# A change to a kernel

A Trainium2 kernel in raw Bass. Each change is traced through the code before it is run; then its result is given, and at the end why.

## The inputs

The reference program's inputs, by name, type and shape:

~~~text
x: float32 [4, 512, 128]
ctx_1024: float32 [4, 77, 128]
L0_ffn_gate_w: float32 [128, 8]
L0_ffn_bias: float32 [8]
L0_ffn_up_w: float32 [8, 128, 512]
L0_ffn_up_b: float32 [8, 512]
L0_ffn_down_w: float32 [8, 512, 128]
L0_ffn_down_b: float32 [8, 128]
L0_ffn_sw_up: float32 [128, 512]
L0_ffn_sb_up: float32 [512]
L0_ffn_sw_down: float32 [512, 128]
L0_ffn_sb_down: float32 [128]
~~~

## The kernel

This version passes the check below. Parts that the changes do not touch are left out, as marked.

~~~python
from contextlib import ExitStack
import concourse.bass as bass
from concourse import mybir
F32 = mybir.dt.float32
F16 = mybir.dt.float16
U32 = mybir.dt.uint32
ALU = mybir.AluOpType
ACT = mybir.ActivationFunctionType
AX_X = mybir.AxisListType.X
P = 128
B, S, H = 4, 512, 128
SMALL = 77
TILES = B * S // P
TPB = S // P
BLOCKS = 16
W = S // BLOCKS
STEPS = SMALL + BLOCKS - 1
LANES = B * BLOCKS
DIST_BOUNDS = 0, 8, 24, 48, STEPS
MASK_BOUNDS = 0, 24, 48, 66, 76, 84
MASK_STEPS = max(b - a for a, b in zip(MASK_BOUNDS, MASK_BOUNDS[1:]))
PATH_BOUNDS = STEPS, 64, 36, 8, 0
PAIRS = 2 * (W + 1)
PAD = BLOCKS - 1
PITCH = B * S
DRAM_ROWS = SMALL + 2 * PAD + (B - 1) * BLOCKS
BIG = 1e30
EPS = 1e-5
E, TOP = 8, 2
I = 4 * H
NCH = I // P
SLOTS = 2
HALVES = 2
ET = 2 * P
PARTS = ET // P
TILES_EACH = B * S // ET
EXPERT_TILES = -(-((TOP * B * S + E * (ET - 1)) // ET) // SLOTS) * SLOTS
ROUNDS = EXPERT_TILES // SLOTS
WSCALE = 256.0
OUT_SCALE = 0.1
def build(nc, x, ctx_in, gate_w, gate_b, up_w, up_b, down_w, down_b, sw_up, sb_up, sw_down, sb_down, out):
    with ExitStack() as stack:
        def sb(name, shape, dt=F32):
            return stack.enter_context(nc.sbuf_tensor(name, shape, dt))
        def sem(name):
            return stack.enter_context(nc.semaphore(name))
        banks = [stack.enter_context(nc.psum_tensor(f"bank{i}", [P, 512], F32)) for i in range(8)]
        arena_a = sb("arena_a", [P, STEPS * (W + 1)])
        arena_b = sb("arena_b", [P, (STEPS + 1) * (W + 1)])
        arena_c = sb("arena_c", [P, STEPS * (W + 1)])
# ... lines 51 to 55 left out
        arena_g = sb("arena_g", [P, (STEPS + 1) * PAIRS])
# ... lines 57 to 65 left out
        x_sb = sb("x_sb", [P, TILES, H])
# ... lines 67 to 69 left out
        eps = sb("eps", [P, 1])
        stats = sb("stats", [P, TILES, 6])
        mv = sb("mv", [P, TILES, 2])
        sd = sb("sd", [P, TILES])
        rstd = sb("rstd", [P, TILES])
        row_and_place = sb("row_and_place", [P, TILES, H + 1])
        y = row_and_place[:, :, 0:H]
        yT = arena_f[:, 0:B * S].rearrange("p (b s) -> p b s", s=S)
        ysqT = arena_f[:, B * S:2 * B * S].rearrange("p (b s) -> p b s", s=S)
# ... lines 79 to 83 left out
        x2 = sb("x2", [P, TILES, H])
# ... lines 85 to 103 left out
        top = sb("top", [P, TOP, TILES])
# ... lines 105 to 107 left out
        pick = sb("pick", [P, TOP, TILES, E])
        picked = sb("picked", [P, TILES, E], F16)
        denom = sb("denom", [P, TILES])
        weight = sb("weight", [P, TOP, TILES])
        part = sb("part", [P, TOP, TILES, E])
        gates = sb("gates", [P, TILES, E + 1])
        before = sb("before", [P, P], F16)
# ... lines 115 to 132 left out
        yT_hi = arena_a[:, 0:TILES * P // 2].bitcast(F16)
        yT_lo = arena_a[:, TILES * P // 2:TILES * P].bitcast(F16)
        by_token = arena_b[:, 0:TILES * H], arena_c[:, 0:TILES * H]
        acc = arena_d[:, 0:TILES * H]
        gatesT = ysqT[0:E + 1, :, :].rearrange("e b s -> e (b s)")
        def within(arena, start, shape, dt=F32):
            n = 1
            for m in shape:
                n *= m
            n = n // 2 if dt == F16 else n
            view = arena[:, start:start + n]
            view = view.bitcast(F16) if dt == F16 else view
            names = " ".join("abc"[:len(shape)])
            sizes = dict(zip("abc", shape))
            return view.rearrange(f"p ({names}) -> p {names}", **sizes), start + n
        x_flat = x_sb[:].rearrange("p n d -> p (n d)")
        total, at = within(x_flat, 0, (2, TPB, H))
        result, at = within(x_flat, at, (2, TPB, H))
        hid, at = within(arena_f, 0, (SLOTS, HALVES, I * PARTS // HALVES))
        hid_hi, at = within(arena_d, TILES * H, (SLOTS, HALVES, I * PARTS // HALVES), F16)
        shared_hi, at = within(arena_d, at, (2, NCH, S), F16)
        y_row, at = within(arena_d, at, (SLOTS, PARTS, H))
        xT_hi, at = within(arena_d, at, (SLOTS, ET), F16)
        xT_lo, at = within(arena_a, TILES * P, (SLOTS, ET), F16)
        hid_lo, at = within(arena_g, 0, (SLOTS, HALVES, I * PARTS // HALVES), F16)
        shared_g, at = within(arena_g, at, (2, S))
        shared_lo, at = within(arena_g, at, (2, NCH, S), F16)
        x_row, at = within(arena_g, at, (SLOTS, PARTS, H + 1))
        row_and_place2, at = within(arena_c, 0, (TILES, H + 1))
        zeros = sb("zeros", [P, H])
        pad_place = sb("pad_place", [P, EXPERT_TILES * PARTS])
        result_place = sb("result_place", [P, EXPERT_TILES * PARTS], U32)
        peak = sb("peak", [P, B, TPB])
        peak_eps = sb("peak_eps", [P, B, TPB])
        inv_peak = sb("inv_peak", [P, B, TPB])
        dist_dram = nc.dram_tensor("dist_dram", (DRAM_ROWS, PITCH), F32, kind="Internal")
        path_dram = nc.dram_tensor("path_dram", (DRAM_ROWS, PITCH), F32, kind="Internal")
        sorted_dram = nc.dram_tensor("sorted_dram", (EXPERT_TILES * ET, H + 1), F32, kind="Internal")
        expert_dram = nc.dram_tensor("expert_dram", (TOP * B * S + EXPERT_TILES * ET, H), F32, kind="Internal")
        x_in = [sem(f"x_in{b}") for b in range(B)]
        ctx_ld = sem("ctx_ld")
# ... lines 174 to 208 left out
        added_in_psum = sem("added_in_psum")
        x2_ready = sem("x2_ready")
# ... lines 211 to 218 left out
        stats2_ready = sem("stats2_ready")
        var2_ready = sem("var2_ready")
        sd2_ready = sem("sd2_ready")
        rstd2_ready = sem("rstd2_ready")
        y2_ready = sem("y2_ready")
        y2T_in_psum = sem("y2T_in_psum")
        y2T_hi_ready = sem("y2T_hi_ready")
        y2T_lo_ready = sem("y2T_lo_ready")
# ... lines 227 to 237 left out
        zeroed = sem("zeroed")
        scattered = sem("scattered")
        second_rows = sem("second_rows")
        place_kept = sem("place_kept")
# ... lines 242 to 244 left out
        xT_ready = sem("xT_ready")
        up_done = sem("up_done")
        gelu_done = sem("gelu_done")
# ... lines 248 to 250 left out
        y_row_ready = sem("y_row_ready")
# ... lines 252 to 256 left out
        s_down_done = sem("s_down_done")
        acc_ready = sem("acc_ready")
        by_token_in = [sem(f"by_token_in{b}") for b in range(B)]
        total_step = sem("total_step")
        tail = sem("tail")
        result_ready = sem("result_ready")
        out_done = [sem(f"out_done{i}") for i in range(2)]
        x_tiles = x.rearrange("b (n p) d -> b p n d", p=P)
        out_tiles = out.rearrange("b (n p) d -> b p n d", p=P)
        UP_BANK, XT_BANK, Y_BANK, S_UP_BANK, S_DOWN_BANK = 0, 4, 5, 6, 7
        S_UP_BANKS = 6, 3
        def batch_tiles(b):
            return slice(b * TPB, (b + 1) * TPB)
        def skewed(dram, s0, s1):
            return bass.AP(tensor=dram, offset=(PAD + s0 - (BLOCKS - 1)) * PITCH + B * S - W,
                           ap=[[PITCH - W, LANES], [PITCH, s1 - s0], [1, W]])
        def matrix_rows(dram, r0, r1, b0=0, b1=B):
            return bass.AP(tensor=dram, offset=(PAD + r0 + BLOCKS * b0) * PITCH + (B - 1 - b0) * S,
                           ap=[[PITCH, r1 - r0], [BLOCKS * PITCH - S, b1 - b0], [1, S]])
        def mask_views(s0, s1):
            odd, even = slice(2 * W + 1, 1, -2), slice(2 * W, 0, -2)
            return goes_on[:, s0:s1, odd], leaves[:, s0:s1, even], leaves[:, s0:s1, odd]
        block = stack.enter_context(nc.Block())
        @block.sync
        def _(sp):
            for b in range(B):
                sp.dma_start(x_sb[:, batch_tiles(b), :], x_tiles[b]).then_inc(x_in[b], 16)
            sp.wait_ge(big_ready, 1)
            for r0 in (-PAD, SMALL):
# ... lines 286 to 300 left out
            sp.dma_start(down_b_all[E:E + 1, :], sb_down.rearrange("(a d) -> a d", a=1)).then_inc(small_ld, 16)
            sp.wait_ge(ffn_const_ready, 1)
            pads = sorted_dram.ap().rearrange("(j p) d -> p j d", p=P)
            with nc.allow_non_contiguous_dma(reason="one number a row, while the warping runs"):
                sp.dma_start(pads[:, :, H:H + 1], pad_place[:].unsqueeze(2)).then_inc(zeroed, 16)
            sp.dma_start(pads[:, :, 0:H], zeros[:].unsqueeze(1).to_broadcast([P, EXPERT_TILES * PARTS, H])).then_inc(zeroed, 16)
            for e in range(E + 1):
                for m in range(2):
# ... lines 309 to 311 left out
                    if m == 0:
                        sp.dma_start(stage[:, 0, :], up_w[e] if e < E else sw_up).then_inc(stage_ld[0], 16)
                    else:
                        src = down_w[e] if e < E else sw_down
# ... lines 316 to 323 left out
            def load(j, k):
                rows = sorted_dram.ap()[bass.ds(j * ET, ET), :].rearrange("(n p) d -> p n d", p=P)
                sp.dma_start(x_row[:, k], rows).then_inc(x_row_in[k], 16)
            sp.wait_ge(scattered, 16 * TOP * TILES)
            for k in range(SLOTS):
                load(k, k)
# ... lines 330 to 348 left out
        def _(pool):
# ... lines 350 to 353 left out
            pool.affine_select(out=ident[:], in_=ident[:], compare_op=ALU.not_equal, fill=1.0, base=0,
                               pattern=[[-1, P]], channel_multiplier=1).then_inc(const_ready, 1)
            pool.memset(big[:], BIG).then_inc(big_ready, 1)
            pool.memset(best[:, :, 0], BIG)
# ... lines 358 to 360 left out
            for e in range(2):
                last = pool.affine_select(out=ends[:, e, :], in_=ends[:, e, :], compare_op=ALU.not_equal, fill=1.0,
                                          base=(e - 1) * (BLOCKS - 1), pattern=[[-BLOCKS, B]], channel_multiplier=1)
            last.then_inc(pads_ready, 1)
            pool.memset(goes_on[:, :, 2::2], 1.0)
            pool.memset(path[:, STEPS, :], 0.0)
# ... lines 367 to 376 left out
                      allow_small_or_imprecise_dtypes=True)
            pool.iota(row_and_place[:, :, H], pattern=[[P, TILES]], base=0, channel_multiplier=1,
                      allow_small_or_imprecise_dtypes=True)
            pool.iota(pad_place[:], pattern=[[P, EXPERT_TILES * PARTS]], base=TOP * B * S, channel_multiplier=1,
                      allow_small_or_imprecise_dtypes=True)
            pool.iota(tile_no[:], pattern=[[1, EXPERT_TILES]], base=0, channel_multiplier=0,
                      allow_small_or_imprecise_dtypes=True).then_inc(pool_step, 1)
            pool.wait_ge(pool_step, 3)
            pool.memset(carry_on[:, :, 0], 0.0)
            pool.affine_select(out=before[:], in_=before[:], compare_op=ALU.is_ge, fill=0.0, base=-1,
                               pattern=[[1, P]], channel_multiplier=-1).then_inc(ffn_const_ready, 1)
            pool.wait_ge(compared, 1)
            pool.memset(leaves[:, :, 0], 0.0)
            pool.memset(leaves[:, STEPS - 1, 1:2], 0.0).then_inc(marks_ready, 1)
            for k, (s0, s1) in enumerate(zip(MASK_BOUNDS, MASK_BOUNDS[1:])):
# ... lines 392 to 395 left out
                pool.wait_ge(compared, s1)
                pool.tensor_scalar(not_left, went_left, -1.0, 1.0, ALU.mult, ALU.add).then_inc(mask_ready, 1)
                pool.wait_ge(mask_ready, 3 * k + 1)
                pool.tensor_tensor(went_up, is_up[:, s0:s1], not_left, ALU.mult).then_inc(mask_ready, 1)
                pool.wait_ge(mask_ready, 3 * k + 2)
                pool.tensor_tensor(went_diag, not_left, went_up, ALU.subtract).then_inc(mask_ready, 1)
            pool.wait_ge(small_hi, 1)
            pool.tensor_tensor(gate_lo[:], gate_ld[:], gate_hi[:], ALU.subtract).then_inc(weights_ready, 1)
            for e in range(E + 1):
                cols = slice(e * I, (e + 1) * I)
                for m, (hi, lo) in enumerate(((up_hi, up_lo), (down_hi, down_lo))):
                    pool.wait_ge(halves_hi, 2 * e + m + 1)
                    pool.tensor_tensor(lo[:, cols], stage[:, m, :], hi[:, cols], ALU.subtract).then_inc(halves_lo, 1)
            pool.wait_ge(path_out, 16 * (len(PATH_BOUNDS) - 1))
            pool.iota(row_and_place2[:, :, H], pattern=[[P, TILES]], base=B * S, channel_multiplier=1,
                      allow_small_or_imprecise_dtypes=True).then_inc(second_rows, 1)
            for b in range(B):
                pool.wait_ge(y2_ready, b + 1)
                pool.tensor_copy(row_and_place2[:, batch_tiles(b), 0:H], y[:, batch_tiles(b), :]
                                 ).then_inc(second_rows, 1)
            pool.wait_ge(zeroed, 16 * 2)
            pool.wait_ge(slots_ready, 1)
            for k, src in enumerate((row_and_place, row_and_place2)):
# ... lines 419 to 424 left out
                    ).then_inc(scattered, 16)
            def keep_place(j):
                pool.wait_ge(x_row_in[j % SLOTS], 16 * (j // SLOTS + 1))
                pool.tensor_copy(result_place[:, j * PARTS:(j + 1) * PARTS], x_row[:, j % SLOTS, :, H]
                                 ).then_inc(place_kept, 1)
            ahead = 2 * SLOTS
            for j in range(ahead):
                keep_place(j)
            for j in range(EXPERT_TILES):
                if j + ahead < EXPERT_TILES:
                    keep_place(j + ahead)
                pool.wait_ge(place_kept, j + 1)
                pool.wait_ge(y_row_ready, j + 1)
                for n in range(PARTS):
                    place_of = result_place[:, j * PARTS + n:j * PARTS + n + 1]
                    pool.indirect_dma_start(
                        out=expert_dram.ap(), in_=y_row[:, j % SLOTS, n, :], in_offset=None,
                        out_offset=bass.IndirectOffsetOnAxis(ap=place_of, axis=0)
                    ).then_inc(y_row_out[j % SLOTS], 16)
        @block.scalar
        def _(act):
            act.dma_start(ctx_sb[:], ctx_in.rearrange("b i d -> i b d")).then_inc(ctx_ld, 16)
            act.wait_ge(ctx_ld, 16)
# ... lines 448 to 453 left out
            for b in range(B):
                t = batch_tiles(b)
                act.wait_ge(var_ready, b + 1)
                act.activation(sd[:, t], mv[:, t, 1], ACT.Sqrt, bias=eps[:]).then_inc(sd_ready, 1)
            for b in range(B):
                act.wait_ge(yT_in_psum, b + 1)
                act.activation(yT[:, b, :], banks[b][:], ACT.Copy).then_inc(yT_ready, 1)
                act.activation(ysqT[:, b, :], banks[b][:], ACT.Square).then_inc(yT_ready, 1)
            for b in range(B):
                act.wait_ge(d2_ready, b + 1)
                act.activation(dist[:, b, :], dist[:, b, :], ACT.Sqrt).then_inc(dist_ready, 1)
            act.wait_ge(small_ld, 16 * 6)
            act.mul(gate_ld[:], gate_ld[:], WSCALE).then_inc(scaled_ready, 1)
            act.wait_ge(biasT_in_psum, 1)
            act.activation(up_bias[:].rearrange("p e c -> p (e c)"), banks[0][:, 0:(E + 1) * NCH], ACT.Copy
                           ).then_inc(up_bias_ready, 1)
            act.wait_ge(scaled_ready, 1)
            act.activation(gate_hi[:], gate_ld[:], ACT.Copy).then_inc(small_hi, 1)
            for e in range(E + 1):
                cols = slice(e * I, (e + 1) * I)
                for m, hi in enumerate((up_hi, down_hi)):
                    n = 2 * e + m
                    act.wait_ge(stage_ld[m], 16 * (e + 1))
                    act.mul(stage[:, m, :], stage[:, m, :], WSCALE).then_inc(scaled_ready, 1)
                    act.wait_ge(scaled_ready, n + 2)
                    act.activation(hi[:, cols], stage[:, m, :], ACT.Copy).then_inc(halves_hi, 1)
            for s1, s0 in zip(PATH_BOUNDS, PATH_BOUNDS[1:]):
                act.wait_ge(path_ready, STEPS - s0)
                act.activation(path_cells[:, s0:s1, :], path[:, s0:s1, 2 * W:0:-2], ACT.Copy).then_inc(cells_ready, 1)
            for b in range(B):
                t = batch_tiles(b)
                act.wait_ge(var2_ready, b + 1)
                act.activation(sd[:, t], mv[:, t, 1], ACT.Sqrt, bias=eps[:]).then_inc(sd2_ready, 1)
            for b in range(B):
                act.wait_ge(y2T_in_psum, b + 1)
                act.activation(yT_hi[:, b * S:(b + 1) * S], banks[4 + b][:], ACT.Copy).then_inc(y2T_hi_ready, 1)
            act.wait_ge(logits_ready, 1)
            act.activation(score[:], logits[:], ACT.Sigmoid).then_inc(score_ready, 1)
            act.wait_ge(gatesT_in_psum, 1)
            for b in range(B):
                act.activation(gatesT[:, b * S:(b + 1) * S], banks[b][0:E + 1, :], ACT.Copy).then_inc(gatesT_ready, 1)
            def shared():
                for n in range(B * NCH):
                    act.wait_ge(s_up_done, n + 1)
                    if n >= 2:
                        act.wait_ge(s_hid_ready, n - 1)
                    act.activation(shared_g[:, n % 2, :], banks[S_UP_BANKS[n % 2]][:], ACT.Gelu,
                                   bias=up_bias[:, E, n % NCH:n % NCH + 1], scale=1.0 / WSCALE).then_inc(s_gelu_done, 1)
            def x_high(j, k):
                act.wait_ge(xT_in_psum, j + 1)
                act.activation(xT_hi[:, k, :], banks[XT_BANK][:, 0:ET], ACT.Copy).then_inc(xT_hi_ready, 1)
            def gelu(j, k, first=False):
                for m in range(HALVES):
                    act.wait_ge(up_done, j * HALVES + (m + 1))
                    if not first:
                        act.wait_ge(hid_ready, j * HALVES + (m + 1 - SLOTS * HALVES))
                    for q in range(NCH // HALVES):
                        cols = slice(q * ET, (q + 1) * ET)
                        bias = tile_bias[:, bass.ds(j, 1), m * (NCH // HALVES) + q]
                        last = act.activation(hid[:, k, m, cols], banks[UP_BANK + HALVES * k + m][:, cols], ACT.Gelu,
                                              bias=bias, scale=1.0 / WSCALE)
                    last.then_inc(gelu_done, 1)
            def y_copy(j, k, i, first=False):
                act.wait_ge(y_done, j + 1)
                if not first:
                    act.wait_ge(y_row_out[k], i * (16 * PARTS))
                act.activation(y_row[:, k].rearrange("p n d -> p (n d)"), banks[Y_BANK][:, 0:PARTS * H], ACT.Copy
                               ).then_inc(y_row_ready, 1)
            shared()
            for k in range(SLOTS):
                x_high(k, k)
# ... lines 525 to 539 left out
                j = EXPERT_TILES - SLOTS + k
                y_copy(j - SLOTS, k, ROUNDS - 2)
                gelu(j, k)
            for k in range(SLOTS):
                y_copy(EXPERT_TILES - SLOTS + k, k, ROUNDS - 1)
        @block.tensor
        def _(pe):
            pe.wait_ge(const_ready, 1)
            pe.wait_ge(ctx_ld, 16)
            for b in range(B):
                mm = pe.transpose(banks[7][:, b * SMALL:(b + 1) * SMALL], ctx_sb[:, b, :], ident[0:SMALL, 0:SMALL])
            mm.then_inc(ctxT_in_psum, 1)
            for b in range(B):
                for n in range(TPB):
                    pe.wait_ge(y_ready, b * TPB + n + 1)
                    mm = pe.transpose(banks[b][:, n * P:(n + 1) * P], y[:, b * TPB + n, :], ident[:])
                mm.then_inc(yT_in_psum, 1)
            pe.wait_ge(ctxT_ready, 1)
            for b in range(B):
# ... lines 559 to 597 left out
            def three_passes(o, a_hi, a_lo, b_hi, b_lo, start, stop):
                pe.matmul(o, a_hi, b_hi, start=start, stop=False)
                pe.matmul(o, a_hi, b_lo, start=False, stop=False)
                return pe.matmul(o, a_lo, b_hi, start=False, stop=stop)
            def shared_up(b, c):
                n = b * NCH + c
                if n == 1:
                    pe.wait_ge(gatesT_ready, B)
                if n >= 2:
                    pe.wait_ge(s_gelu_done, n - 1)
                w = slice(E * I + c * P, E * I + (c + 1) * P)
                t = slice(b * S, (b + 1) * S)
                three_passes(banks[S_UP_BANKS[n % 2]][:], up_hi[:, w], up_lo[:, w], yT_hi[:, t], yT_lo[:, t],
                             True, True).then_inc(s_up_done, 1)
            def shared_down(b, n):
                if n == 0:
                    pe.wait_ge(s_hid_ready, (b + 1) * NCH)
                    if b:
                        pe.wait_ge(acc_ready, b)
                o = banks[S_DOWN_BANK][:, n * H:(n + 1) * H]
                t = b * TPB + n
# ... lines 619 to 624 left out
                if n == TPB - 1:
                    mm.then_inc(s_down_done, 1)
            def shared():
                for b in range(B + 1):
                    for n in range(NCH):
                        if b < B:
                            shared_up(b, n)
                        if b:
                            shared_down(b - 1, n)
            expert_reg = [pe.alloc_register(f"expert{k}") for k in range(SLOTS)]
            def turn(j, k, r, first=False):
                pe.wait_ge(x_row_in[k], (r + 1) * 16)
                if not first:
                    pe.wait_ge(xT_ready, j)
                for n in range(PARTS):
                    mm = pe.transpose(banks[XT_BANK][:, n * P:(n + 1) * P], x_row[:, k, n, 0:H], ident[:])
                mm.then_inc(xT_in_psum, 1)
            def up(j, k, first=False):
                pe.reg_load(expert_reg[k], tile_expert[0:1, bass.ds(j, 1)])
                e = pe.snap(expert_reg[k], min_val=0, max_val=E - 1)
                pe.wait_ge(xT_ready, j + 1)
                for m in range(HALVES):
                    if not first:
                        pe.wait_ge(gelu_done, j * HALVES + (m + 1 - SLOTS * HALVES))
                    for q in range(NCH // HALVES):
                        c = m * (NCH // HALVES) + q
                        o = banks[UP_BANK + HALVES * k + m][:, q * ET:(q + 1) * ET]
                        w = bass.ds(e * I + c * P, P)
                        mm = three_passes(o, up_hi[:, w], up_lo[:, w], xT_hi[:, k, :], xT_lo[:, k, :], True, True)
                    mm.then_inc(up_done, 1)
            def down(j, k, first=False):
                e = pe.snap(expert_reg[k], min_val=0, max_val=E - 1)
                pe.wait_ge(hid_ready, j * HALVES + HALVES)
                if not first:
                    pe.wait_ge(y_row_ready, j)
                for n in range(PARTS):
                    for c in range(NCH):
                        w = bass.ds(e * I + c * P, P)
                        m, q = c // (NCH // HALVES), c % (NCH // HALVES)
                        h = slice(q * ET + n * P, q * ET + (n + 1) * P)
                        mm = three_passes(banks[Y_BANK][:, n * H:(n + 1) * H], hid_hi[:, k, m, h], hid_lo[:, k, m, h],
                                          down_hi[:, w], down_lo[:, w], c == 0, c == NCH - 1)
                mm.then_inc(y_done, 1)
            shared()
            pe.wait_ge(table_ready, 1)
            for k in range(SLOTS):
                turn(k, k, 0, first=(k == 0))
            for k in range(SLOTS):
                up(k, k, first=True)
                turn(SLOTS + k, k, 1)
            for k in range(SLOTS):
                down(k, k, first=(k == 0))
                up(SLOTS + k, k)
                turn(2 * SLOTS + k, k, 2)
            with pe.Fori(2, ROUNDS - 1) as i:
# ... lines 680 to 683 left out
                    turn(j + SLOTS, k, i + 1)
            for k in range(SLOTS):
                down(EXPERT_TILES - 2 * SLOTS + k, k)
                up(EXPERT_TILES - SLOTS + k, k)
            for k in range(SLOTS):
                down(EXPERT_TILES - SLOTS + k, k)
        @block.vector
        def _(dve):
            def norm_stats(src, b, stats_sem, var_sem):
                for n in range(b * TPB, (b + 1) * TPB):
                    ins = dve.bn_stats(stats[:, n, :], src[:, n, :])
                ins.then_inc(stats_sem, 1)
                dve.wait_ge(stats_sem, b + 1)
                for n in range(b * TPB, (b + 1) * TPB):
                    ins = dve.bn_aggr(mv[:, n, :], stats[:, n, :])
                ins.then_inc(var_sem, 1)
            def norm_apply(src, b, sd_sem, rstd_sem, y_sem):
                t = batch_tiles(b)
                dve.wait_ge(sd_sem, b + 1)
                dve.reciprocal(rstd[:, t], sd[:, t]).then_inc(rstd_sem, 1)
                dve.wait_ge(rstd_sem, b + 1)
                for n in range(b * TPB, (b + 1) * TPB):
                    ins = dve.tensor_scalar(y[:, n, :], src[:, n, :], mv[:, n, 0:1], rstd[:, n:n + 1],
                                            ALU.subtract, ALU.mult)
                    if y_sem is y_ready:
                        ins.then_inc(y_sem, 1)
                if y_sem is not y_ready:
                    ins.then_inc(y_sem, 1)
# ... lines 712 to 763 left out
            for n, s in enumerate(reversed(range(STEPS))):
# ... lines 765 to 773 left out
                dve.wait_ge(back_inputs_ready, 2 * (n + 1))
                dve.tensor_tensor_scan(path[:, s, 0:PAIRS - 1], goes_on[:, s, 0:PAIRS - 1], inflow[:, 0:PAIRS - 1],
                                       edge[:, s % 2:s % 2 + 1], ALU.mult, ALU.max).then_inc(path_ready, 1)
            for b in range(B):
                t = batch_tiles(b)
                dve.wait_ge(added_in_psum, b + 1)
                dve.tensor_tensor(x2[:, t, :].rearrange("p n d -> p (n d)"), banks[b][:],
                                  x_sb[:, t, :].rearrange("p n d -> p (n d)"), ALU.add).then_inc(x2_ready, 1)
                dve.wait_ge(x2_ready, b + 1)
                norm_stats(x2, b, stats2_ready, var2_ready)
            for b in range(B):
                norm_apply(x2, b, sd2_ready, rstd2_ready, y2_ready)
            for b in range(B):
                dve.wait_ge(y2T_hi_ready, b + 1)
                dve.tensor_tensor(yT_lo[:, b * S:(b + 1) * S], banks[4 + b][:], yT_hi[:, b * S:(b + 1) * S],
                                  ALU.subtract).then_inc(y2T_lo_ready, 1)
            def per_tile(v):
                return v.unsqueeze(2).to_broadcast([P, TILES, E])
            def per_expert(v):
                return v.unsqueeze(1).to_broadcast([P, TILES, E])
            def each_tile(v, n=TILES):
                return v.unsqueeze(2).to_broadcast([P, E, n])
            steps = [0]
            def routed(ins):
                steps[0] += 1
                ins.then_inc(route, 1)
                dve.wait_ge(route, steps[0])
            dve.wait_ge(logits_in_psum, 1)
            dve.scalar_tensor_tensor(logits[:], banks[0][:, 0:TILES * E].rearrange("p (n e) -> p n e", e=E),
                                     1.0 / WSCALE, per_expert(gate_b_sb[:]), ALU.mult, ALU.add).then_inc(logits_ready, 1)
            dve.wait_ge(score_ready, 1)
            for k, sc in enumerate((score, score2)):
# ... lines 806 to 810 left out
                if k == 0:
                    routed(dve.scalar_tensor_tensor(score2[:], pick[:, 0], -4.0, score[:], ALU.mult, ALU.add))
            dve.tensor_tensor(picked[:], pick[:, 0], pick[:, 1], ALU.add).then_inc(picked_ready, 1)
            routed(dve.scalar_tensor_tensor(denom[:], top[:, 0, :], 1e-6, top[:, 1, :], ALU.add, ALU.add))
            routed(dve.reciprocal(denom[:], denom[:]))
            for k in range(TOP):
                routed(dve.tensor_tensor(weight[:, k, :], top[:, k, :], denom[:], ALU.mult))
            dve.wait_ge(ranks_in_psum, 1)
            routed(dve.tensor_copy(in_tile[:], banks[5][:, 0:P].rearrange("p (n e) -> p e n", e=E)))
            routed(dve.tensor_tensor_scan(running[:].rearrange("p e n -> p (e n)"),
# ... lines 821 to 833 left out
            routed(dve.tensor_reduce(slot_f[:], part[:], AX_X, ALU.add))
            dve.tensor_copy(slot[:], slot_f[:].rearrange("p k n -> p (k n)")).then_inc(slots_ready, 1)
            for k in range(TOP):
                routed(dve.scalar_tensor_tensor(part[:, k], pick[:, k], WSCALE, per_tile(weight[:, k, :]),
                                                ALU.mult, ALU.mult))
            dve.tensor_tensor(gates[:, :, 0:E], part[:, 0], part[:, 1], ALU.add).then_inc(gates_ready, 1)
            def every_tile(v):
                return v.unsqueeze(1).to_broadcast([P, EXPERT_TILES, E])
# ... lines 842 to 853 left out
            def shared():
                for b in range(B + 1):
                    for c in range(NCH if b < B else 0):
                        n = b * NCH + c
                        dve.wait_ge(s_gelu_done, n + 1)
                        if b >= 2:
                            dve.wait_ge(s_down_done, b - 1)
                        dve.tensor_copy(shared_hi[:, b % 2, c, :], shared_g[:, n % 2, :]).then_inc(s_hi_ready, 1)
                        dve.wait_ge(s_hi_ready, n + 1)
                        dve.tensor_tensor(shared_lo[:, b % 2, c, :], shared_g[:, n % 2, :], shared_hi[:, b % 2, c, :],
                                          ALU.subtract).then_inc(s_hid_ready, 1)
                    if b:
                        done = b - 1
                        dve.wait_ge(s_down_done, done + 1)
                        dve.tensor_copy(acc[:, done * S:(done + 1) * S], banks[S_DOWN_BANK][:]).then_inc(acc_ready, 1)
            def x_low(j, k):
                dve.wait_ge(xT_hi_ready, j + 1)
                dve.tensor_tensor(xT_lo[:, k, :], banks[XT_BANK][:, 0:ET], xT_hi[:, k, :], ALU.subtract
                                  ).then_inc(xT_ready, 1)
            def hidden_halves(j, k, first=False):
                for m in range(HALVES):
                    dve.wait_ge(gelu_done, j * HALVES + (m + 1))
                    if m == 0 and not first:
                        dve.wait_ge(y_done, j - 1)
                    dve.tensor_copy(hid_hi[:, k, m, :], hid[:, k, m, :]).then_inc(hid_hi_ready, 1)
                    dve.wait_ge(hid_hi_ready, j * HALVES + (m + 1))
                    dve.tensor_tensor(hid_lo[:, k, m, :], hid[:, k, m, :], hid_hi[:, k, m, :], ALU.subtract
                                      ).then_inc(hid_ready, 1)
# ... lines 882 to 891 left out
            for k in range(SLOTS):
                hidden_halves(EXPERT_TILES - SLOTS + k, k)
            for b in range(B):
                tot, tsteps = total[:, b % 2], b * TOP * TPB
                dve.wait_ge(acc_ready, b + 1)
                dve.wait_ge(by_token_in[b], 16 * TOP)
                for k in range(TOP):
                    if k:
                        dve.wait_ge(total_step, tsteps + k * TPB)
                    for n in range(TPB):
                        t = b * TPB + n
                        prev = tot[:, n, :] if k else acc[:, t * H:(t + 1) * H]
                        dve.scalar_tensor_tensor(tot[:, n, :], by_token[k][:, t * H:(t + 1) * H],
                                                 weight[:, k, t:t + 1], prev, ALU.mult, ALU.add).then_inc(total_step, 1)
                dve.wait_ge(total_step, tsteps + TOP * TPB)
                dve.tensor_reduce(peak[:, b, :], tot, AX_X, ALU.max, apply_absolute_value=True).then_inc(tail, 1)
                dve.wait_ge(tail, 4 * b + 1)
                dve.tensor_scalar(peak_eps[:, b, :], peak[:, b, :], OUT_SCALE / WSCALE, 1e-6, ALU.mult, ALU.add
                                  ).then_inc(tail, 1)
                dve.wait_ge(tail, 4 * b + 2)
                dve.reciprocal(peak[:, b, :], peak_eps[:, b, :]).then_inc(tail, 1)
                dve.wait_ge(tail, 4 * b + 3)
                dve.tensor_scalar(inv_peak[:, b, :], peak[:, b, :], OUT_SCALE / WSCALE, None, ALU.mult
                                  ).then_inc(tail, 1)
                dve.wait_ge(tail, 4 * b + 4)
                if b >= 2:
                    dve.wait_ge(out_done[b % 2], 16 * (b // 2))
                for n in range(TPB):
# ... lines 920 to 922 left out
_INS = ["x", "ctx_1024"] + ["L0_ffn_" + n for n in ("gate_w", "bias", "up_w", "up_b", "down_w", "down_b",
                                                   "sw_up", "sb_up", "sw_down", "sb_down")]
def kernel(**inputs):
# ... lines 926 to 930 left out
    for name in _INS:
        a = np.ascontiguousarray(inputs[name])
        arrays[f"in_{name}"] = a
        args.append(nc.dram_tensor(f"in_{name}", a.shape, mybir.dt.from_np(a.dtype), kind="ExternalInput").ap())
    args.append(nc.dram_tensor("out_0", (B, S, H), F32, kind="ExternalOutput").ap())
# ... lines 936 to 939 left out
~~~

## The check

Each version is built for the chip and then run in the instruction-level simulator with its race detector on. The run must end, and the outputs must be finite and agree with the reference within bounds. A version can fail by a data race, a semaphore race, a deadlock, NaN or inf, wrong values, a read of memory that it has not written, or a refusal by the build. The simulator fills memory that was never written with NaN and refuses most reads of bytes that still belong to an earlier tile.

## Change 1, to the kernel above

~~~diff
--- before.py
+++ after.py
@@ -72,7 +72,8 @@
         mv = sb("mv", [P, TILES, 2])
         sd = sb("sd", [P, TILES])
         rstd = sb("rstd", [P, TILES])
-        row_and_place = sb("row_and_place", [P, TILES, H + 1])
+        shift = sb("shift", [P, TILES])
+        row_and_place = sb("row_and_place", [P, TILES, H + 2])
         y = row_and_place[:, :, 0:H]
         yT = arena_f[:, 0:B * S].rearrange("p (b s) -> p b s", s=S)
         ysqT = arena_f[:, B * S:2 * B * S].rearrange("p (b s) -> p b s", s=S)
@@ -108,7 +109,6 @@
         pick = sb("pick", [P, TOP, TILES, E])
         picked = sb("picked", [P, TILES, E], F16)
         denom = sb("denom", [P, TILES])
-        weight = sb("weight", [P, TOP, TILES])
         part = sb("part", [P, TOP, TILES, E])
         gates = sb("gates", [P, TILES, E + 1])
         before = sb("before", [P, P], F16)
@@ -157,17 +157,19 @@
         hid_lo, at = within(arena_g, 0, (SLOTS, HALVES, I * PARTS // HALVES), F16)
         shared_g, at = within(arena_g, at, (2, S))
         shared_lo, at = within(arena_g, at, (2, NCH, S), F16)
-        x_row, at = within(arena_g, at, (SLOTS, PARTS, H + 1))
-        row_and_place2, at = within(arena_c, 0, (TILES, H + 1))
+        x_row, at = within(arena_g, at, (SLOTS, PARTS, H + 2))
+        row_and_place2, at = within(arena_c, 0, (TILES, H + 2))
+        weight = row_and_place[:, :, H + 1], row_and_place2[:, :, H + 1]
         zeros = sb("zeros", [P, H])
-        pad_place = sb("pad_place", [P, EXPERT_TILES * PARTS])
+        pad_place = sb("pad_place", [P, EXPERT_TILES * PARTS, 2])
+        result_weight = sb("result_weight", [P, EXPERT_TILES * PARTS])
         result_place = sb("result_place", [P, EXPERT_TILES * PARTS], U32)
         peak = sb("peak", [P, B, TPB])
         peak_eps = sb("peak_eps", [P, B, TPB])
         inv_peak = sb("inv_peak", [P, B, TPB])
         dist_dram = nc.dram_tensor("dist_dram", (DRAM_ROWS, PITCH), F32, kind="Internal")
         path_dram = nc.dram_tensor("path_dram", (DRAM_ROWS, PITCH), F32, kind="Internal")
-        sorted_dram = nc.dram_tensor("sorted_dram", (EXPERT_TILES * ET, H + 1), F32, kind="Internal")
+        sorted_dram = nc.dram_tensor("sorted_dram", (EXPERT_TILES * ET, H + 2), F32, kind="Internal")
         expert_dram = nc.dram_tensor("expert_dram", (TOP * B * S + EXPERT_TILES * ET, H), F32, kind="Internal")
         x_in = [sem(f"x_in{b}") for b in range(B)]
         ctx_ld = sem("ctx_ld")
@@ -220,6 +222,7 @@
         var2_ready = sem("var2_ready")
         sd2_ready = sem("sd2_ready")
         rstd2_ready = sem("rstd2_ready")
+        shift_ready = sem("shift_ready")
         y2_ready = sem("y2_ready")
         y2T_in_psum = sem("y2T_in_psum")
         y2T_hi_ready = sem("y2T_hi_ready")
@@ -257,14 +260,15 @@
         s_down_done = sem("s_down_done")
         acc_ready = sem("acc_ready")
         by_token_in = [sem(f"by_token_in{b}") for b in range(B)]
-        total_step = sem("total_step")
+        pair_ready = sem("pair_ready")
         tail = sem("tail")
         result_ready = sem("result_ready")
         out_done = [sem(f"out_done{i}") for i in range(2)]
         x_tiles = x.rearrange("b (n p) d -> b p n d", p=P)
         out_tiles = out.rearrange("b (n p) d -> b p n d", p=P)
-        UP_BANK, XT_BANK, Y_BANK, S_UP_BANK, S_DOWN_BANK = 0, 4, 5, 6, 7
+        UP_BANK, XT_BANK, S_DOWN_BANK = 0, 4, 7
         S_UP_BANKS = 6, 3
+        Y_BANKS = 5, 6
         def batch_tiles(b):
             return slice(b * TPB, (b + 1) * TPB)
         def skewed(dram, s0, s1):
@@ -301,8 +305,8 @@
             sp.dma_start(down_b_all[E:E + 1, :], sb_down.rearrange("(a d) -> a d", a=1)).then_inc(small_ld, 16)
             sp.wait_ge(ffn_const_ready, 1)
             pads = sorted_dram.ap().rearrange("(j p) d -> p j d", p=P)
-            with nc.allow_non_contiguous_dma(reason="one number a row, while the warping runs"):
-                sp.dma_start(pads[:, :, H:H + 1], pad_place[:].unsqueeze(2)).then_inc(zeroed, 16)
+            with nc.allow_non_contiguous_dma(reason="two numbers a row, while the warping runs"):
+                sp.dma_start(pads[:, :, H:H + 2], pad_place[:]).then_inc(zeroed, 16)
             sp.dma_start(pads[:, :, 0:H], zeros[:].unsqueeze(1).to_broadcast([P, EXPERT_TILES * PARTS, H])).then_inc(zeroed, 16)
             for e in range(E + 1):
                 for m in range(2):
@@ -377,7 +381,8 @@
                       allow_small_or_imprecise_dtypes=True)
             pool.iota(row_and_place[:, :, H], pattern=[[P, TILES]], base=0, channel_multiplier=1,
                       allow_small_or_imprecise_dtypes=True)
-            pool.iota(pad_place[:], pattern=[[P, EXPERT_TILES * PARTS]], base=TOP * B * S, channel_multiplier=1,
+            pool.memset(pad_place[:, :, 1], 0.0)
+            pool.iota(pad_place[:, :, 0], pattern=[[P, EXPERT_TILES * PARTS]], base=TOP * B * S, channel_multiplier=1,
                       allow_small_or_imprecise_dtypes=True)
             pool.iota(tile_no[:], pattern=[[1, EXPERT_TILES]], base=0, channel_multiplier=0,
                       allow_small_or_imprecise_dtypes=True).then_inc(pool_step, 1)
@@ -425,6 +430,7 @@
                     ).then_inc(scattered, 16)
             def keep_place(j):
                 pool.wait_ge(x_row_in[j % SLOTS], 16 * (j // SLOTS + 1))
+                pool.tensor_copy(result_weight[:, j * PARTS:(j + 1) * PARTS], x_row[:, j % SLOTS, :, H + 1])
                 pool.tensor_copy(result_place[:, j * PARTS:(j + 1) * PARTS], x_row[:, j % SLOTS, :, H]
                                  ).then_inc(place_kept, 1)
             ahead = 2 * SLOTS
@@ -441,6 +447,11 @@
                         out=expert_dram.ap(), in_=y_row[:, j % SLOTS, n, :], in_offset=None,
                         out_offset=bass.IndirectOffsetOnAxis(ap=place_of, axis=0)
                     ).then_inc(y_row_out[j % SLOTS], 16)
+            for b in range(B):
+                cols = slice(b * S, (b + 1) * S)
+                pool.wait_ge(by_token_in[b], 16 * TOP)
+                pool.tensor_tensor(by_token[0][:, cols], by_token[0][:, cols], by_token[1][:, cols], ALU.add
+                                   ).then_inc(pair_ready, 1)
         @block.scalar
         def _(act):
             act.dma_start(ctx_sb[:], ctx_in.rearrange("b i d -> i b d")).then_inc(ctx_ld, 16)
@@ -480,13 +491,21 @@
             for s1, s0 in zip(PATH_BOUNDS, PATH_BOUNDS[1:]):
                 act.wait_ge(path_ready, STEPS - s0)
                 act.activation(path_cells[:, s0:s1, :], path[:, s0:s1, 2 * W:0:-2], ACT.Copy).then_inc(cells_ready, 1)
-            for b in range(B):
-                t = batch_tiles(b)
-                act.wait_ge(var2_ready, b + 1)
-                act.activation(sd[:, t], mv[:, t, 1], ACT.Sqrt, bias=eps[:]).then_inc(sd2_ready, 1)
-            for b in range(B):
-                act.wait_ge(y2T_in_psum, b + 1)
-                act.activation(yT_hi[:, b * S:(b + 1) * S], banks[4 + b][:], ACT.Copy).then_inc(y2T_hi_ready, 1)
+            for b in range(B + 2):
+                if b < B:
+                    t = batch_tiles(b)
+                    act.wait_ge(var2_ready, b + 1)
+                    act.activation(sd[:, t], mv[:, t, 1], ACT.Sqrt, bias=eps[:]).then_inc(sd2_ready, 1)
+                if 0 < b <= B:
+                    act.wait_ge(shift_ready, b)
+                    for t in range((b - 1) * TPB, b * TPB):
+                        last = act.activation(y[:, t, :], x2[:, t, :], ACT.Identity, bias=shift[:, t:t + 1],
+                                              scale=rstd[:, t:t + 1])
+                    last.then_inc(y2_ready, 1)
+                if b > 1:
+                    act.wait_ge(y2T_in_psum, b - 1)
+                    act.activation(yT_hi[:, (b - 2) * S:(b - 1) * S], banks[4 + b - 2][:], ACT.Copy
+                                   ).then_inc(y2T_hi_ready, 1)
             act.wait_ge(logits_ready, 1)
             act.activation(score[:], logits[:], ACT.Sigmoid).then_inc(score_ready, 1)
             act.wait_ge(gatesT_in_psum, 1)
@@ -517,8 +536,10 @@
                 act.wait_ge(y_done, j + 1)
                 if not first:
                     act.wait_ge(y_row_out[k], i * (16 * PARTS))
-                act.activation(y_row[:, k].rearrange("p n d -> p (n d)"), banks[Y_BANK][:, 0:PARTS * H], ACT.Copy
-                               ).then_inc(y_row_ready, 1)
+                for n in range(PARTS):
+                    last = act.activation(y_row[:, k, n], banks[Y_BANKS[k]][:, n * H:(n + 1) * H], ACT.Copy,
+                                          scale=result_weight[:, bass.ds(j * PARTS + n, 1)])
+                last.then_inc(y_row_ready, 1)
             shared()
             for k in range(SLOTS):
                 x_high(k, k)
@@ -639,30 +660,25 @@
                 for n in range(PARTS):
                     mm = pe.transpose(banks[XT_BANK][:, n * P:(n + 1) * P], x_row[:, k, n, 0:H], ident[:])
                 mm.then_inc(xT_in_psum, 1)
-            def up(j, k, first=False):
+            def up(j, k):
                 pe.reg_load(expert_reg[k], tile_expert[0:1, bass.ds(j, 1)])
                 e = pe.snap(expert_reg[k], min_val=0, max_val=E - 1)
-                pe.wait_ge(xT_ready, j + 1)
                 for m in range(HALVES):
-                    if not first:
-                        pe.wait_ge(gelu_done, j * HALVES + (m + 1 - SLOTS * HALVES))
                     for q in range(NCH // HALVES):
                         c = m * (NCH // HALVES) + q
                         o = banks[UP_BANK + HALVES * k + m][:, q * ET:(q + 1) * ET]
                         w = bass.ds(e * I + c * P, P)
                         mm = three_passes(o, up_hi[:, w], up_lo[:, w], xT_hi[:, k, :], xT_lo[:, k, :], True, True)
                     mm.then_inc(up_done, 1)
-            def down(j, k, first=False):
+            def down(j, k):
                 e = pe.snap(expert_reg[k], min_val=0, max_val=E - 1)
                 pe.wait_ge(hid_ready, j * HALVES + HALVES)
-                if not first:
-                    pe.wait_ge(y_row_ready, j)
                 for n in range(PARTS):
                     for c in range(NCH):
                         w = bass.ds(e * I + c * P, P)
                         m, q = c // (NCH // HALVES), c % (NCH // HALVES)
                         h = slice(q * ET + n * P, q * ET + (n + 1) * P)
-                        mm = three_passes(banks[Y_BANK][:, n * H:(n + 1) * H], hid_hi[:, k, m, h], hid_lo[:, k, m, h],
+                        mm = three_passes(banks[Y_BANKS[k]][:, n * H:(n + 1) * H], hid_hi[:, k, m, h], hid_lo[:, k, m, h],
                                           down_hi[:, w], down_lo[:, w], c == 0, c == NCH - 1)
                 mm.then_inc(y_done, 1)
             shared()
@@ -670,10 +686,10 @@
             for k in range(SLOTS):
                 turn(k, k, 0, first=(k == 0))
             for k in range(SLOTS):
-                up(k, k, first=True)
+                up(k, k)
                 turn(SLOTS + k, k, 1)
             for k in range(SLOTS):
-                down(k, k, first=(k == 0))
+                down(k, k)
                 up(SLOTS + k, k)
                 turn(2 * SLOTS + k, k, 2)
             with pe.Fori(2, ROUNDS - 1) as i:
@@ -684,6 +700,8 @@
                     turn(j + SLOTS, k, i + 1)
             for k in range(SLOTS):
                 down(EXPERT_TILES - 2 * SLOTS + k, k)
+                if k == SLOTS - 1:
+                    pe.wait_ge(xT_ready, EXPERT_TILES)
                 up(EXPERT_TILES - SLOTS + k, k)
             for k in range(SLOTS):
                 down(EXPERT_TILES - SLOTS + k, k)
@@ -774,15 +792,21 @@
                 dve.wait_ge(back_inputs_ready, 2 * (n + 1))
                 dve.tensor_tensor_scan(path[:, s, 0:PAIRS - 1], goes_on[:, s, 0:PAIRS - 1], inflow[:, 0:PAIRS - 1],
                                        edge[:, s % 2:s % 2 + 1], ALU.mult, ALU.max).then_inc(path_ready, 1)
-            for b in range(B):
-                t = batch_tiles(b)
-                dve.wait_ge(added_in_psum, b + 1)
-                dve.tensor_tensor(x2[:, t, :].rearrange("p n d -> p (n d)"), banks[b][:],
-                                  x_sb[:, t, :].rearrange("p n d -> p (n d)"), ALU.add).then_inc(x2_ready, 1)
-                dve.wait_ge(x2_ready, b + 1)
-                norm_stats(x2, b, stats2_ready, var2_ready)
-            for b in range(B):
-                norm_apply(x2, b, sd2_ready, rstd2_ready, y2_ready)
+            for b in range(B + 1):
+                if b < B:
+                    t = batch_tiles(b)
+                    dve.wait_ge(added_in_psum, b + 1)
+                    dve.tensor_tensor(x2[:, t, :].rearrange("p n d -> p (n d)"), banks[b][:],
+                                      x_sb[:, t, :].rearrange("p n d -> p (n d)"), ALU.add).then_inc(x2_ready, 1)
+                    dve.wait_ge(x2_ready, b + 1)
+                    norm_stats(x2, b, stats2_ready, var2_ready)
+                if b:
+                    t = batch_tiles(b - 1)
+                    dve.wait_ge(sd2_ready, b)
+                    dve.reciprocal(rstd[:, t], sd[:, t]).then_inc(rstd2_ready, 1)
+                    dve.wait_ge(rstd2_ready, b)
+                    dve.scalar_tensor_tensor(shift[:, t], mv[:, t, 0], -1.0, rstd[:, t], ALU.mult, ALU.mult
+                                             ).then_inc(shift_ready, 1)
             for b in range(B):
                 dve.wait_ge(y2T_hi_ready, b + 1)
                 dve.tensor_tensor(yT_lo[:, b * S:(b + 1) * S], banks[4 + b][:], yT_hi[:, b * S:(b + 1) * S],
@@ -814,7 +838,7 @@
             routed(dve.scalar_tensor_tensor(denom[:], top[:, 0, :], 1e-6, top[:, 1, :], ALU.add, ALU.add))
             routed(dve.reciprocal(denom[:], denom[:]))
             for k in range(TOP):
-                routed(dve.tensor_tensor(weight[:, k, :], top[:, k, :], denom[:], ALU.mult))
+                routed(dve.tensor_tensor(weight[k], top[:, k, :], denom[:], ALU.mult))
             dve.wait_ge(ranks_in_psum, 1)
             routed(dve.tensor_copy(in_tile[:], banks[5][:, 0:P].rearrange("p (n e) -> p e n", e=E)))
             routed(dve.tensor_tensor_scan(running[:].rearrange("p e n -> p (e n)"),
@@ -834,7 +858,7 @@
             routed(dve.tensor_reduce(slot_f[:], part[:], AX_X, ALU.add))
             dve.tensor_copy(slot[:], slot_f[:].rearrange("p k n -> p (k n)")).then_inc(slots_ready, 1)
             for k in range(TOP):
-                routed(dve.scalar_tensor_tensor(part[:, k], pick[:, k], WSCALE, per_tile(weight[:, k, :]),
+                routed(dve.scalar_tensor_tensor(part[:, k], pick[:, k], WSCALE, per_tile(weight[k]),
                                                 ALU.mult, ALU.mult))
             dve.tensor_tensor(gates[:, :, 0:E], part[:, 0], part[:, 1], ALU.add).then_inc(gates_ready, 1)
             def every_tile(v):
@@ -892,28 +916,22 @@
             for k in range(SLOTS):
                 hidden_halves(EXPERT_TILES - SLOTS + k, k)
             for b in range(B):
-                tot, tsteps = total[:, b % 2], b * TOP * TPB
-                dve.wait_ge(acc_ready, b + 1)
-                dve.wait_ge(by_token_in[b], 16 * TOP)
-                for k in range(TOP):
-                    if k:
-                        dve.wait_ge(total_step, tsteps + k * TPB)
-                    for n in range(TPB):
-                        t = b * TPB + n
-                        prev = tot[:, n, :] if k else acc[:, t * H:(t + 1) * H]
-                        dve.scalar_tensor_tensor(tot[:, n, :], by_token[k][:, t * H:(t + 1) * H],
-                                                 weight[:, k, t:t + 1], prev, ALU.mult, ALU.add).then_inc(total_step, 1)
-                dve.wait_ge(total_step, tsteps + TOP * TPB)
+                tot = total[:, b % 2]
+                flat = tot.rearrange("p n d -> p (n d)")
+                dve.wait_ge(pair_ready, b + 1)
+                dve.tensor_tensor(flat, by_token[0][:, b * S:(b + 1) * S], acc[:, b * S:(b + 1) * S], ALU.add
+                                  ).then_inc(tail, 1)
+                dve.wait_ge(tail, 5 * b + 1)
                 dve.tensor_reduce(peak[:, b, :], tot, AX_X, ALU.max, apply_absolute_value=True).then_inc(tail, 1)
-                dve.wait_ge(tail, 4 * b + 1)
+                dve.wait_ge(tail, 5 * b + 2)
                 dve.tensor_scalar(peak_eps[:, b, :], peak[:, b, :], OUT_SCALE / WSCALE, 1e-6, ALU.mult, ALU.add
                                   ).then_inc(tail, 1)
-                dve.wait_ge(tail, 4 * b + 2)
+                dve.wait_ge(tail, 5 * b + 3)
                 dve.reciprocal(peak[:, b, :], peak_eps[:, b, :]).then_inc(tail, 1)
-                dve.wait_ge(tail, 4 * b + 3)
+                dve.wait_ge(tail, 5 * b + 4)
                 dve.tensor_scalar(inv_peak[:, b, :], peak[:, b, :], OUT_SCALE / WSCALE, None, ALU.mult
                                   ).then_inc(tail, 1)
-                dve.wait_ge(tail, 4 * b + 4)
+                dve.wait_ge(tail, 5 * b + 5)
                 if b >= 2:
                     dve.wait_ge(out_done[b % 2], 16 * (b // 2))
                 for n in range(TPB):
~~~

### Trace

1. Diff, in order.
   - `shift` is new. `row_and_place`, `x_row`, `row_and_place2` and `sorted_dram` rows grow to H + 2. `weight` moves into column H + 1. `pad_place` gets a pair per row. `result_weight` is new.
   - `shift_ready` and `pair_ready` are new, and `total_step` goes. `Y_BANKS = 5, 6` replaces bank 5.
   - The pad DMA writes two columns. Pool gains the memset, the weight copy in `keep_place` and the pair add.
   - ACT's second norm is interleaved and writes `y`. `y_copy` scales by `result_weight`.
   - PE `up` loses its `xT_ready` and `gelu_done` waits, and `down` loses `y_row_ready`. One `xT_ready` wait is added near the end.
   - DVE computes `shift`. The tail uses `pair_ready` and five `tail` counts per batch, and loses `acc_ready`.

2. Sizes. STEPS = 92, so `arena_c` has 92*33 = 3036 floats, and `row_and_place2` takes 16*130 = 2080. `arena_g` has 93*66 = 6138. `hid_lo` ends at 1024, `shared_g` at 2048, `shared_lo` at 4096 and `x_row` at 4096 + 520 = 4616. Both fit. EXPERT_TILES = 24 and ROUNDS = 12.

3. Who writes column H + 1 before the scatter? DVE writes `weight[k]` through `routed`, before `slots_ready`, and Pool waits `slots_ready`. Pool's iota and copies touch only column H and columns 0:H. `weight[1]` lies in `arena_c`; its write follows the logits, which depend on the path data, so the earlier users are past. `by_token[1]` later overwrites it, after its last read. The scatter source lines are left out (419 to 424). The pad memset and iota precede `ffn_const_ready`, which SP awaits.

4. Second norm. At b=0 DVE writes x2 and statistics, and ACT takes Sqrt at `var2_ready` 1. At b=1 DVE makes the statistics of batch 1, waits `sd2_ready` 1, writes rstd, waits `rstd2_ready` 1 and increments `shift_ready` to 1. ACT then takes Sqrt of batch 1, waits `shift_ready` 1 and writes tiles 0 to 3 of `y`. At b=2 ACT awaits `y2T_in_psum` 1, after `y2_ready` 1. At b=4 ACT finishes `y` of batch 3, and b=5 copies the last transpose. No wait points backwards. Identity gives rstd*x2 - mean*rstd, the same value. The per-partition scale and bias are legal ACT operands.

5. Is the `xT_ready` wait missed in `up`? `turn(1)` waits 1 before `up(0)`; `turn(2)` waits 2 before `up(1)`; `turn(3)` waits 3 before `up(2)`. In the middle, `turn(j+1)` waits j+1 before `up(j)`. At the end `turn(23)` waited 23, enough for `up(22)`, and the added wait of 24 covers `up(23)`. The middle loop lines are partly left out. The order holds.

6. Are the up banks free? `up(2)` rewrites banks 0 and 1, read by `gelu(0)`. `down(0)` before it waits `hid_ready` 2, which DVE raises only after `gelu_done` 2. At the end `down(21)` waits `hid_ready` 44, covering `gelu(21)` before `up(23)`. First use of bank 3 by `up(1)` follows `xT_ready` 2, hence `x_high` behind ACT's whole `shared()`.

7. Are banks 5 and 6 free? `down(j)` rewrites the bank that `y_copy(j-2)` read. It waits `hid_ready` 2j+2, thus `gelu(j)`, which ACT's strict FIFO places behind `y_copy(j-2)`, as the printed tail shows. Bank 6's last shared gelu precedes `gelu(1)`. The bank split closes.

8. Tail. Pool waits `by_token_in[b]` 32, adds two SBUF operands and raises `pair_ready`. DVE waits b+1, and the tail counts 5b+1 to 5b+5 match five increments. `acc[3]` was written by DVE itself long before; later DVE results such as `hid_hi_ready` were awaited since, so it has landed. The last lines of the output stage are left out. Pool's adds depend on nothing in the tail, so no cycle.

9. Who orders `result_weight` before `y_copy`? The writer is `pool.tensor_copy(result_weight[...], x_row[..., H + 1])`, with completion shown by the next copy's `place_kept`. ACT never waits `place_kept`; it waits `y_done` j+1 and, after the first round, `y_row_out[k]`. For tile 0, `y_done` 1 comes from `down(0)`, behind `turn(2)`, which waits for the load of tile 2 into slot 0. That load must follow `place_kept` 1 if slot reuse is guarded; the SP lines are left out. Tile 1 goes the same way through `turn(3)`.

10. Middle, tile 10: `down(10)` is behind `turn(12)`, whose load reuses slot 0 after tile 10's place was kept. The same reasoning reaches tile 21 through `turn(23)`.

11. Last, tiles 22 and 23: no load 24 or 25 exists. `y_copy(22, 0, 11)` waits `y_row_out[0]` >= 352, meaning scatters of tiles 0, 2, ... 20. Pool issues scatter 20 after `pool.wait_ge(place_kept, 21)`, while tile 22's weight copy is proven by 23. `y_copy(23)` waits scatter 21, issued after `place_kept` 22, while 24 is needed. Both copies precede those scatters in Pool's program order (issued at j = 18 and 19).

12. Does that program order suffice? The Trainium skill's GPSIMD page says consecutive Pool instructions are no barrier between the Q7 cores, and that completion gates whatever waits on the semaphore. A scatter's issue is not a completion of the copies issued before it. The other path, `y_done` 23, runs through `x_row_in`, PE, ACT and DVE, and contains no Pool completion. No semaphore therefore orders these two weight writes with ACT's reads, though in time they are far apart.

13. Weighing: banks, removed PE waits, norm and tail close. The exposed access is ACT's read of `result_weight[:, 44:48]` for tiles 22 and 23. A detector that follows completion semaphores should report it; one that carries Pool queue order into the scatter would accept it. The forecast is a data race there, with sizeable doubt.

Verdict before the run: it fails with a data race (chance of passing: 50 in 100).

### Result

The version failed with a data race.

~~~text
RaceCondition: Single-core race (core 0)
READ(result_weight) without proper synchronization with prior op WRITE(result_weight) which is Pool instruction #193, but this READ is only synchronized with Pool instructions through #190.
Prior Instruction I-625 :  PL TensorCopy wait:S[x_row_in0]>=192 out=[dt.float32@result_weight_set+44:[[48, 128], [1, 2]]] in=[dt.float32@arena_g_set+4225:[[6138, 128], [130, 2]]] 
Current Instruction I-1120 : ACT Activation wait:S[y_row_out0]>=352 out=[dt.float32@arena_d_set+5120:[[6072, 128], [1, 128]]] in=[dt.float32@bank5_set:[[512, 128], [1, 128]], 0, dt.float32@result_weight_set+44:[[48, 128], [1, 1]], 0] func=ActivationFunctionType.Copy 
~~~

## Trying a fix

Steps 11 and 12 found this fault. Pool #193 is tile 22's copy to `result_weight[:, 44:46]`, read from slot 0. ACT's `y_copy` for tile 22 waits `y_row_out0` at 352, which reaches only Pool #190. Tile 23 has the same gap; `y_copy` needs a `place_kept` wait.

~~~diff
--- before.py
+++ after.py
@@ -537,4 +537,5 @@
                 if not first:
                     act.wait_ge(y_row_out[k], i * (16 * PARTS))
+                act.wait_ge(place_kept, j + 1)
                 for n in range(PARTS):
                     last = act.activation(y_row[:, k, n], banks[Y_BANKS[k]][:, n * H:(n + 1) * H], ACT.Copy,
~~~

Count j + 1 of `place_kept` completes the place copy that follows tile j's weight copy, so both columns are covered, for tile 23 too. Pool raises it after the x_row load and before it waits for that tile's `y_row_ready`, so no cycle arises. All increments come from Pool in order. What remains is a race that this one hid, in the tail with `pair_ready` or in the `arena_c` reuse; both look ordered, but some SP lines are left out. Chance of passing: 86 in 100.

The patched version passed the check.

The patch cures the fault for tiles 22 and 23 under the check; it was not run on a chip. For tiles 0 to 21 the wait likely repeats an order that the left-out load guard gives. No part of the change is lost. One reading is too firm: "which reaches only Pool #190". The message gives #190 as ACT's whole proof and ties it to no wait; the `y_done` path likely supplies it.

## Why change 1 failed

The deciding rule, from the message and agreeing with the Trainium skill's GPSIMD page, is that being issued earlier on Pool is not being complete; a wait on the completion is needed. Before the change `keep_place` filled only `result_place`, and its reader, the scatter on Pool, stood behind `pool.wait_ge(place_kept, j + 1)`. ACT read nothing that `keep_place` wrote.

Scatters 18 to 20 lie between tile 22's copy and its read, and scatters 19 to 21 for tile 23. Whether a read goes wrong was not tried on a chip.

The trace in hindsight. Steps 11 and 12 decided it, and the counts in step 11 recount correctly. One sentence of step 12 is false if the load guard is there: the path through `y_done` 23 does not lack every Pool completion, since by steps 9 and 10 the load of tile 23 carries the copies through tile 21; it lacks only those of tiles 22 and 23, so the conclusion stands. Steps 9 and 10 rested on that left-out SP guard; "through #190" makes it likely. Steps 5, 6 and 10 leaned on the partly left-out PE loop, step 7 on the partly left-out ACT lines, step 3 on the left-out scatter source. "in time they are far apart" in step 12 was a guess that no run shows. The result settles the doubt of step 13: the checker does not carry Pool queue order into a scatter's completion. The patched version keeps the bank split, the removed PE waits and the new norm and tail, so under the check those closings hold.

To carry over. When a buffer filled by a Pool copy gains a reader on another engine, check the last tiles of the loop: with no further load to carry the copy's completion, a scatter issued later on Pool does not prove it unless Pool had waited for the copy before issuing that scatter, and the reader needs a wait that carries the copy's completion, directly or through a chain of waits.
